# A change to a kernel

A Trainium2 kernel in raw Bass. Each change is traced through the code before it is run; then its result is given, and at the end why.

## The inputs

From the reference program:

~~~python
kernel_name = 'mk_flamingo_gated_d1_seqx_r8_b9fb14'
~~~

The reference program's inputs, by name, type and shape:

~~~text
x: float32 [128, 64, 128]
ctx_1024: float32 [128, 64, 128]
fside_Bx1xSxS2_0: float32 [128, 1, 64, 64]
g_xattn: float32 [1]
g_ffn: float32 [1]
L0_xattn_Wq: float32 [1024, 128]
L0_xattn_Wk: float32 [1024, 128]
L0_xattn_Wv: float32 [1024, 128]
L0_xattn_Wo: float32 [128, 1024]
L0_ffn_Wg: float32 [128, 8]
L0_ffn_bg: float32 [8]
L0_ffn_W1: float32 [8, 128, 256]
L0_ffn_b1: float32 [8, 256]
L0_ffn_W2: float32 [8, 256, 128]
L0_ffn_b2: float32 [8, 128]
~~~

## The kernel

This version passes the check below. Parts that the changes do not touch are left out, as marked.

~~~python
from contextlib import ExitStack
import concourse.bass as bass
from concourse import mybir
F32 = mybir.dt.float32
F16 = mybir.dt.float16
I32 = mybir.dt.int32
ALU = mybir.AluOpType
ACT = mybir.ActivationFunctionType
AX = mybir.AxisListType
B, S, D = 128, 64, 128
H, DV = 16, 64
E, HID = 8, 256
EPS = 1e-5
P = 128
N = 512
NBANK = 8
NSCORE = 2
TILES = B // 2
GT = N // P
GB = N // S
GROUPS = B // GB
JG = H // 2
C = H * DV // P
CL = 4
HC = HID // P
WS = 32.0
NX, NX2, NPB = 4, 2, 3
U = 2 * P
CHUNKS = (4, 4, 4, 3, 1)
ENDS = [sum(CHUNKS[:k + 1]) for k in range(len(CHUNKS))]
CHUNK_OF = [k for k, m in enumerate(CHUNKS) for _ in range(m)]
CAP = [N * m for m in CHUNKS]
MAX_I = max(CAP) // U
MAX_TILES = 4 * max(CHUNKS) + 7
SLOTS_IN = (0, 1, 2, 0, 3)
ROWS = [E * max(CAP[k] for k in range(len(CHUNKS)) if SLOTS_IN[k] == i) + 8 * U for i in range(4)]
ZERO_STEP = 1024
ZEROED = [(i, n) for i in range(4) for n in range(ROWS[i] * D // P // ZERO_STEP)]
UNITS = [k for k, m in enumerate(CHUNKS) for _ in range(4 * m + 7)]
FIRST_UNIT = [UNITS.index(k) for k in range(len(CHUNKS))]
LAST_UNIT = [FIRST_UNIT[k] + UNITS.count(k) - 1 for k in range(len(CHUNKS))]
NW, NR, NG = 6, 3, 4
B1_AT, B2_AT, WPACK = HID + HC * D, HID + HC * D + HC, HID + HC * D + HC + D
W1H_AT, W1L_AT, W2H_AT, W2L_AT = 0, HID, 2 * HID, 2 * HID + HC * D
def unit_steps():
    ready = [GB * (e + 2) + 1 for e in ENDS]
    steps = []
    for n, k in enumerate(UNITS):
        window = ready[k + 1] - ready[k] if k + 1 < len(ready) and ENDS[k] + 2 < GROUPS else 1
        at = ready[k] + (n - FIRST_UNIT[k]) * window // UNITS.count(k)
        steps.append(max(at, steps[-1] + 1) if steps else at)
    return steps
def combine_steps():
    steps = []
    for idx in range(GROUPS * GT):
        at = UNIT_STEP[LAST_UNIT[CHUNK_OF[idx // GT]]] + 5
        steps.append(max(at, steps[-1] + 1) if steps else at)
    return steps
UNIT_STEP = unit_steps()
COMBINE_STEP = combine_steps()
FIRST, LAST = -GB, COMBINE_STEP[-1] + 4
def within(i, n):
    return 0 <= i < n
def unit_at(s):
    return UNIT_STEP.index(s) if s in UNIT_STEP else None
def combine_at(s):
    return COMBINE_STEP.index(s) if s in COMBINE_STEP else None
def three_passes(e, dst, lhs, rhs, start=True, stop=True):
    e.matmul(dst, lhs[0], rhs[0], start=start, stop=False, skip_group_check=True)
    e.matmul(dst, lhs[0], rhs[1], start=False, stop=False, skip_group_check=True)
    return e.matmul(dst, lhs[1], rhs[0], start=False, stop=stop, skip_group_check=True)
def flamingo_block(nc, x, ctx, mask, g_xattn, g_ffn, Wq, Wk, Wv, Wo, Wg, bg, W1, b1, W2, b2, out):
    stack = ExitStack()
    with stack:
        def sb(name, shape, dt=F32):
            return stack.enter_context(nc.sbuf_tensor(name, shape, dt))
        def sem(name):
            return stack.enter_context(nc.semaphore(name))
# ... lines 79 to 87 left out
        aH, aL = (sb(f"a{p}", [P, H, D], F16) for p in "HL")
# ... lines 89 to 101 left out
        shift = sb("shift", [P, 2, GT])
# ... lines 103 to 105 left out
        xtH, xtL = (sb(f"xt{p}", [P, 2, N], F16) for p in "HL")
        ctH, ctL = (sb(f"ct{p}", [P, 2, N], F16) for p in "HL")
        qH, qL = (sb(f"q{p}", [P, 2, JG, GB, 2, S], F16) for p in "HL")
# ... lines 109 to 148 left out
        def as_f32(tensor, pattern):
            return tensor.rearrange(pattern).bitcast(F32)
# ... lines 151 to 162 left out
        slot_xtH, slot_xtL = (sb(f"slot_xt{p}", [P, 2, U], F16) for p in "HL")
        hidH, hidL = (sb(f"hid{p}", [P, 2, HC * U], F16) for p in "HL")
        x2_back = sb("x2_back", [P, 2, GT, D])
        q_bytes = [as_f32(q[:, :, :, :, :, :], "p a b c d e -> p (a b c d e)") for q in (qH, qL)]
        wq_raw = q_bytes[0][0:DV, 0:2048].rearrange("p (h d) -> p h d", h=H)
        wk_raw = q_bytes[0][0:DV, 2048:4096].rearrange("p (h d) -> p h d", h=H)
        wv_raw = q_bytes[1][:, 0:1024].rearrange("p (c d) -> p c d", c=C)
        wo_raw = q_bytes[1][:, 1024:2048].rearrange("p (c d) -> p c d", c=C)
        wg_raw = q_bytes[1][:, 2176:2176 + E]
        bank = [stack.enter_context(nc.psum_tensor(f"bank{i}", [P, N], F32)) for i in range(NBANK)]
        w_dram = nc.dram_tensor("expert_weights", (E, P, WPACK), F32).ap()
        x2_dram = nc.dram_tensor("x2_rows", (B, S, D), F32).ap()
        slots = [nc.dram_tensor(f"slots{i}", (ROWS[i], D), F32).ap() for i in range(4)]
        s_load = {name: sem(f"loaded_{name}") for name in (
            "Wq", "Wk", "Wv", "Wo", "Wg", "W1", "W2", "bg", "g_xattn", "g_ffn")}
        s_x = [sem(f"loaded_x{i}") for i in range(NX)]
        s_ctx = [sem(f"loaded_ctx{i}") for i in range(2)]
        s_mask = sem("loaded_mask")
        s_place = [[sem(f"placed_v{buf}{g2}") for g2 in range(2)] for buf in range(2)]
        s_w_dram = sem("weights_in_dram")
        s_zeroed = [sem(f"slots_zeroed{i}") for i in range(4)]
# ... lines 184 to 190 left out
        s_gather = [sem(f"gathered{i}") for i in range(NG)]
        s_wpe, s_xT, s_ctxT, s_x2T = sem("weights_pe"), sem("xT"), sem("ctxT"), sem("x2T")
        s_q, s_v, s_scores, s_pt, s_pv, s_wo = (sem(n) for n in ("q", "v", "scores", "pt", "pv", "wo"))
        s_logit, s_pos, s_slotT, s_hid, s_y = (sem(n) for n in ("logit", "positions", "slotT", "hid", "y"))
        s_wact, s_xT_high, s_ctxT_high = (sem(n) for n in ("weights_high", "xT_high", "ctxT_high"))
        s_q_high, s_v_high, s_exp, s_pt_high, s_pt_out, s_o_high = (
            sem(n) for n in ("q_high", "v_high", "exp", "pt_high", "pt_out", "o_high"))
        s_tanh, s_gate_exp, s_x2T_high, s_slot_high, s_relu, s_hid_high = (
            sem(n) for n in ("tanh", "gate_exp", "x2T_high", "slot_high", "relu", "hid_high"))
        s_wdve, s_scale = sem("weights_low"), sem("out_scale")
        s_xT_low, s_ctxT_low, s_x2T_low = sem("xT_low"), sem("ctxT_low"), sem("x2T_low")
        s_q_low = [sem(f"q_low{i}") for i in range(2)]
        s_v_low, s_max, s_shift, s_sum, s_inv, s_o_low, s_res = (
            sem(n) for n in ("v_low", "max", "shift", "sum", "inverse", "o_low", "residual"))
        s_marked, s_mask_in = sem("score_banks_marked"), sem("mask_in_bank")
        s_ln = [{k: sem(f"ln{w}_{k}") for k in ("stats", "aggr", "var", "shift", "rows")} for w in range(2)]
        s_logit_in, s_gt, s_eq, s_gmax, s_gshift = (sem(n) for n in ("logit_in", "gt", "eq", "gate_max", "gate_shift"))
        s_rank, s_picked, s_onehot, s_weighed, s_pexp, s_psum, s_pinv, s_weight = (
            sem(n) for n in ("rank", "picked", "onehot", "weighed", "pick_exp", "pick_sum", "pick_inv", "pick_weight"))
        s_count_new, s_count, s_place_at, s_slot_of, s_slot_f, s_slot = (
            sem(n) for n in ("count_new", "count", "place_at", "slot_of", "slot_f", "slot"))
        s_over, s_tiles_of, s_tiles_tri, s_tiles_before, s_tiles_to, s_passed, s_expert, s_passed_tiles, s_base, s_start, s_list = (
            sem(n) for n in ("over", "tiles_of", "tiles_tri", "tiles_before", "tiles_to", "passed", "tile_expert", "passed_tiles",
                             "tile_base", "tile_start", "tile_list"))
        s_slot_low, s_y_out, s_first, s_both = (sem(n) for n in ("slot_low", "y_out", "first_expert", "both_experts"))
        s_zero, s_ident, s_one, s_tri, s_half, s_vzero, s_tables = (
            sem(n) for n in ("ident_zero", "ident", "tri_one", "tri", "minus_half", "v_zero", "tables"))
        s_rstd = [sem(f"rstd{w}") for w in range(2)]
        s_pt_low, s_normal, s_before, s_above, s_hid_low = (
            sem(n) for n in ("pt_low", "normal", "rank_before", "rank_add", "hid_low"))
        def q_lowered(g, h):
            return s_q_low[h % 2], g * (H // 2) + h // 2 + 1
        def x_loaded(g):
            return s_x[g % NX], 16 * (g // NX + 1)
        def ctx_loaded(g):
            return s_ctx[g % 2], 16 * (g // 2 + 1)
        def placed(t, g2):
            return s_place[t % 2][g2], 64 * (t // 2 + 1)
        def x2_stored(g):
            return s_x2_out[g % 2], 16 * (g // 2 + 1)
        def scattered(g):
            return s_scatter[g % 2], 16 * 2 * GT * (g // 2 + 1)
        def unit_rows_in(n):
            return s_rows_in[n % NR], 16 * (n // NR + 1)
        def unit_weights_in(n):
            return s_w_in[n % NW], 16 * (n // NW + 1)
        def unit_stored(n):
            return s_y_stored[n % 2], 16 * (n // 2 + 1)
        score_bank, turn = bank[:NSCORE], bank[NSCORE:]
        taken, bank_of = [], {}
        def bk(*name):
            return bank_of[name]
        def evicted(name):
            kind, *at = name
            if kind == "Q":
                g, h = at
                return [(s_q_high, g * H + h + 1), q_lowered(g, h)]
            if kind == "V":
                return [(s_v_low, 2 * at[0] + at[1] + 1)]
            if kind == "PT":
                return [(s_pt_high, at[0] + 1), (s_pt_out, at[0] + 1)]
            if kind == "positions":
                g = at[0]
                counted = [(s_over, CHUNK_OF[g] + 1)] if g + 1 in ENDS else []
                return [(s_place_at, g + 1)] + counted
            counted = {"weights": s_wdve, "xT": s_xT_low, "ctxT": s_ctxT_low, "x2T": s_x2T_low,
                       "logit": s_logit_in, "PV": s_o_low, "Wo": s_res, "slotT": s_slot_low, "hid": s_relu, "y": s_y_out}
            return [(counted[kind], at[0] + 1)]
        def take_bank(*name):
            bank_of[name] = turn[len(taken) % len(turn)]
            taken.append(name)
            return evicted(taken[-1 - len(turn)]) if len(taken) > len(turn) else []
        block = stack.enter_context(nc.Block())
        @block.tensor
        def _(pe):
            def transposes(name, g, src, after, count):
                for freed in take_bank(name, g):
                    pe.wait_ge(*freed)
                pe.wait_ge(*after)
                for t in range(GT):
                    last = pe.transpose(bk(name, g)[:, t * P:(t + 1) * P], src[:, t, :], ident[:, :])
                last.then_inc(count, 1)
            def queries(g, h):
                for freed in take_bank("Q", g, h):
                    pe.wait_ge(*freed)
                if h == 0:
                    pe.wait_ge(s_xT_low, g + 1)
                if g == 0 and h % 4 == 0:
                    pe.wait_ge(s_wdve, h // 4 + 1)
                three_passes(pe, bk("Q", g, h)[:, :], (aH[:, h, :], aL[:, h, :]),
                             (xtH[:, g % 2, :], xtL[:, g % 2, :])).then_inc(s_q, 1)
            def values(t, g2):
                g, i = t // GT, t % GT
                for freed in take_bank("V", t, g2):
                    pe.wait_ge(*freed)
                if i == 0:
                    pe.wait_ge(s_ctxT_low, g + 1)
                if t == 0:
                    pe.wait_ge(s_wdve, H // 4 + 2)
                three_passes(pe, bk("V", t, g2)[:, :], [c[:, g % 2, i * P:(i + 1) * P] for c in (ctH, ctL)],
                             [w[:, g2, :, :, :].rearrange("p a d c -> p (a d c)") for w in (wvH, wvL)]).then_inc(s_v, 1)
            def scores(b):
                g, i = b // GB, b % GB
                cols = slice(i * S, (i + 1) * S)
                pe.wait_ge(s_mask_in, b + 1)
                if i == 0:
                    pe.wait_ge(*q_lowered(g, H - 2))
                    pe.wait_ge(*q_lowered(g, H - 1))
                    pe.wait_ge(s_ctxT_low, g + 1)
                dst = score_bank[b % NSCORE]
                for jg in range(JG):
                    lhs = [q[:, g % 2, jg, i, :, :].rearrange("p a q -> p (a q)") for q in (qH, qL)]
                    last = three_passes(pe, dst[:, jg * S:(jg + 1) * S], lhs,
                                        (ctH[:, g % 2, cols], ctL[:, g % 2, cols]), start=False)
                last.then_inc(s_scores, 1)
            def transpose_probs(b):
                for freed in take_bank("PT", b):
                    pe.wait_ge(*freed)
                pe.wait_ge(s_normal, b + 1)
                p = prob[:, b % NPB, :, :].rearrange("p j k -> p (j k)")
                for j in range(4):
                    last = pe.transpose(bk("PT", b)[:, j * P:(j + 1) * P], p[:, j * P:(j + 1) * P], ident[:, :])
                last.then_inc(s_pt, 1)
            def probs_values(b):
                t = b // 2
                for freed in take_bank("PV", b):
                    pe.wait_ge(*freed)
                pe.wait_ge(s_pt_low, b + 1)
                pe.wait_ge(*placed(t, 0))
                pe.wait_ge(*placed(t, 1))
                for c in range(C):
                    cols = slice(c * S, (c + 1) * S)
                    lhs = [v[:, t % 2, b % 2, c // CL, :, :, c % CL].rearrange("p g d -> p (g d)") for v in (vdH, vdL)]
                    last = three_passes(pe, bk("PV", b)[:, cols], lhs, (ptH[:, b % 2, cols], ptL[:, b % 2, cols]))
                last.then_inc(s_pv, 1)
            def project_out(t):
                for freed in take_bank("Wo", t):
                    pe.wait_ge(*freed)
                if t == 0:
                    pe.wait_ge(s_wdve, H // 4 + 4)
                pe.wait_ge(s_o_low, 2 * t + 2)
                for c in range(C):
                    lhs = [o[:, t % 2, c, :, :].rearrange("p b q -> p (b q)") for o in (otH, otL)]
                    last = three_passes(pe, bk("Wo", t)[:, 0:D], lhs, (woH[:, c, :], woL[:, c, :]),
                                        start=(c == 0), stop=(c == C - 1))
                last.then_inc(s_wo, 1)
            def route(g):
                for freed in take_bank("logit", g):
                    pe.wait_ge(*freed)
                if g == 0:
                    pe.wait_ge(s_wdve, H // 4 + 5)
                pe.wait_ge(s_x2T_low, g + 1)
                for t in range(GT):
                    last = three_passes(pe, bk("logit", g)[:, t * E:(t + 1) * E],
                                        [half[:, t * P:(t + 1) * P] for half in (x2tH, x2tL)], (wgH[:, :], wgL[:, :]))
                last.then_inc(s_logit, 1)
            def positions(g):
                k = CHUNK_OF[g]
                first, last_of = g == ENDS[k] - CHUNKS[k], g + 1 == ENDS[k]
                for freed in take_bank("positions", g):
                    pe.wait_ge(*freed)
                pe.wait_ge(s_picked, g + 1)
                pe.wait_ge(s_count, g + 1)
                dst, chosen = bk("positions", g), picked16[:, g % 2]
                if last_of:
                    pe.matmul(dst[:, GT * E:(GT + 1) * E], ones16[:, :], count16[:, g % 2, :], start=True, stop=True)
                if not first:
                    pe.matmul(dst[:, 0:GT * E].rearrange("p (t e) -> p t e", t=GT), ones16[:, :],
                              count16[:, (g - 1) % 2, :].unsqueeze(1).to_broadcast([P, GT, E]),
                              start=True, stop=False, skip_group_check=True)
                for t in range(GT - 1):
                    pe.matmul(dst[:, (t + 1) * E:GT * E].rearrange("p (t e) -> p t e", e=E), ones16[:, :],
                              chosen[:, t, :].unsqueeze(1).to_broadcast([P, GT - 1 - t, E]),
                              start=(first and t == 0), stop=False, skip_group_check=True)
                pe.matmul(dst[:, 0:GT * E], before16[:, :], chosen.rearrange("p t e -> p (t e)"),
                          start=False, stop=True, skip_group_check=True).then_inc(s_pos, 1)
            def turn_slots(n):
                for freed in take_bank("slotT", n):
                    pe.wait_ge(*freed)
                pe.wait_ge(*unit_rows_in(n))
                for t in range(2):
                    last = pe.transpose(bk("slotT", n)[:, t * P:(t + 1) * P], slot_rows[:, n % NR, t, :], ident[:, :])
                last.then_inc(s_slotT, 1)
            def hidden(n):
                for freed in take_bank("hid", n):
                    pe.wait_ge(*freed)
                pe.wait_ge(*unit_weights_in(n))
                pe.wait_ge(s_slot_low, n + 1)
                w1 = w_ring16[:, n % NW, :]
                for c in range(HC):
                    cols = c * P
                    last = three_passes(pe, bk("hid", n)[:, c * U:(c + 1) * U],
                                        [w1[:, w + cols:w + cols + P] for w in (W1H_AT, W1L_AT)],
                                        [x[:, n % 2, :] for x in (slot_xtH, slot_xtL)])
                last.then_inc(s_hid, 1)
            def expert_out(n):
                for freed in take_bank("y", n):
                    pe.wait_ge(*freed)
                pe.wait_ge(s_hid_low, n + 1)
                w2 = w_ring16[:, n % NW, :]
                for t in range(2):
                    for c in range(HC):
                        at, cols = c * U + t * P, c * D
                        last = three_passes(pe, bk("y", n)[:, t * D:(t + 1) * D],
                                            [h[:, n % 2, at:at + P] for h in (hidH, hidL)],
                                            [w2[:, w + cols:w + cols + D] for w in (W2H_AT, W2L_AT)],
                                            start=(c == 0), stop=(c == HC - 1))
                last.then_inc(s_y, 1)
# ... lines 399 to 412 left out
            for k, (what, raw) in enumerate((("Wv", wv_raw), ("Wo", wo_raw))):
                pe.wait_ge(s_load[what], 16)
                for n in range(C // CL):
                    at = H // 4 + 2 * k + n
                    for freed in take_bank("weights", at):
                        pe.wait_ge(*freed)
                    for i in range(4):
                        last = pe.transpose(bk("weights", at)[:, i * P:(i + 1) * P], raw[:, 4 * n + i, :], ident[:, :])
                    last.then_inc(s_wpe, 1)
            transposes("xT", 0, xhat, (s_ln[0]["rows"], 1), s_xT)
            for s in range(FIRST, LAST):
                g, i = s // GB, s % GB
                sooner = 2 if s < 0 else 0
                if within(g + 1, GROUPS):
                    queries(g + 1, 2 * i)
                if within(s // 2, TILES):
                    values(s // 2, s % 2)
                if within(g + 1, GROUPS):
                    queries(g + 1, 2 * i + 1)
                if i == 0 and within(g - 2, GROUPS):
                    route(g - 2)
                if unit_at(s) is not None:
                    turn_slots(unit_at(s))
                if within(s, B):
                    scores(s)
                if within(s - 2, B):
                    transpose_probs(s - 2)
                if unit_at(s - 1) is not None:
                    hidden(unit_at(s - 1))
                if i == 2 and within(g - 2, GROUPS):
                    positions(g - 2)
                if within(s - 3, B):
                    probs_values(s - 3)
                if s % 2 == 1 and within((s - 5) // 2, TILES):
                    project_out((s - 5) // 2)
                if unit_at(s - 2) is not None:
                    expert_out(unit_at(s - 2))
                if i == 6 and within(g + 2, GROUPS):
                    transposes("xT", g + 2, xhat, (s_ln[0]["rows"], g + 3), s_xT)
                if i == 6 - sooner and within(g + 1, GROUPS):
                    transposes("ctxT", g + 1, ctx_raw[:, (g + 1) % 2], ctx_loaded(g + 1), s_ctxT)
                if i == 7 and within(g - 1, GROUPS):
                    transposes("x2T", g - 1, x2hat[:, (g - 1) % 2], (s_ln[1]["rows"], g), s_x2T)
        @block.scalar
        def _(act):
            def queries_high(g, h):
                act.wait_ge(s_q, g * H + h + 1)
                if h == 0 and g >= 2:
                    act.wait_ge(s_scores, GB * (g - 1))
                if h == 0 and g == 0:
                    act.wait_ge(s_wdve, H // 4 + 5)
                j, h2, g2 = h // 4, h % 4 // 2, h % 2
                act.activation(qH[:, g % 2, 2 * j + g2, :, h2, :], bk("Q", g, h)[:, :].rearrange("p (b q) -> p b q", b=GB),
                               ACT.Copy).then_inc(s_q_high, 1)
            def transposed_high(name, g, high, after, freed, count):
                act.wait_ge(after, g + 1)
                if freed is not None:
                    act.wait_ge(*freed)
                act.activation(high, bk(name, g)[:, :], ACT.Copy).then_inc(count, 1)
            def ln_rows(w, g, src, dst, freed):
                act.wait_ge(s_ln[w]["shift"], g + 1)
                if freed is not None:
                    act.wait_ge(*freed)
                for t in range(GT):
                    last = act.activation(dst[:, t, :], src[:, t, :], ACT.Identity, bias=shift[:, w, t:t + 1],
                                          scale=rstd[:, w, t:t + 1])
                last.then_inc(s_ln[w]["rows"], 1)
            def mask_into_bank(b):
                g, i = b // GB, b % GB
                if b == 0:
                    act.wait_ge(s_marked, 1)
                if i == 0:
                    act.wait_ge(s_mask, 32 * (g + 1))
                if b >= NSCORE:
                    act.wait_ge(s_shift, b - NSCORE + 1)
                act.activation(score_bank[b % NSCORE][:, :].rearrange("p (j k) -> p j k", j=JG),
                               mask_raw[:, g % 2, i, :].unsqueeze(1).to_broadcast([P, JG, S]),
                               ACT.Copy, scale=WS).then_inc(s_mask_in, 1)
            def slots_high(n):
                act.wait_ge(s_slotT, n + 1)
                if n >= 2:
                    act.wait_ge(s_hid, n - 1)
                act.activation(slot_xtH[:, n % 2, :], bk("slotT", n)[:, 0:U], ACT.Copy).then_inc(s_slot_high, 1)
            def hidden_relu(n):
                act.wait_ge(s_hid, n + 1)
                if n >= 2:
                    act.wait_ge(s_hid_low, n - 1)
                for c in range(HC):
                    cols = slice(c * U, (c + 1) * U)
                    last = act.activation(hid[:, n % 2, cols], bk("hid", n)[:, cols], ACT.Relu,
                                          bias=w_ring[:, n % NW, B1_AT + c:B1_AT + c + 1], scale=1.0 / WS)
                last.then_inc(s_relu, 1)
            def hidden_high(n):
                act.wait_ge(s_relu, n + 1)
                if n >= 2:
                    act.wait_ge(s_y, n - 1)
                act.activation(hidH[:, n % 2, :], hid[:, n % 2, :], ACT.Copy).then_inc(s_hid_high, 1)
            def expert_weights_high(what, at, half):
                some = slice(half * E // 2, (half + 1) * E // 2)
                act.wait_ge(s_load[what], 16)
                act.activation(halves16[:, some, at:at + HID], raw[:, some, :], ACT.Copy, scale=WS).then_inc(s_wact, 1)
            ln_rows(0, 0, x_raw[:, 0], xhat[:, :, :], None)
            for n in range(H // 4):
                act.wait_ge(s_wpe, n + 1)
                act.activation(aH[:, 4 * n:4 * n + 4, :].rearrange("p h d -> p (h d)"), bk("weights", n)[:, :],
                               ACT.Copy, scale=WS).then_inc(s_wact, 1)
            for n in range(2):
                at = H // 4 + n
                act.wait_ge(s_wpe, at + 1)
                act.activation(wvH[:, :, n, :, :], bk("weights", at)[:, :].rearrange("p (c g d) -> p g d c", c=CL, g=2),
                               ACT.Copy, scale=WS).then_inc(s_wact, 1)
            for n in range(2):
                at = H // 4 + 2 + n
                act.wait_ge(s_wpe, at + 1)
                act.activation(woH[:, 4 * n:4 * n + 4, :], bk("weights", at)[:, :].rearrange("p (c d) -> p c d", c=4),
                               ACT.Copy, scale=WS).then_inc(s_wact, 1)
            act.wait_ge(s_load["Wg"], 16)
            act.activation(wgH[:, :], wg_raw, ACT.Copy, scale=WS).then_inc(s_wact, 1)
            transposed_high("xT", 0, xtH[:, 0, :], s_xT, None, s_xT_high)
            for s in range(FIRST, LAST):
                g, i = s // GB, s % GB
                sooner = 2 if s < 0 else 0
                if within(g + 1, GROUPS):
                    queries_high(g + 1, 2 * i)
                if within(s // 2, TILES):
                    t, g2 = s // 2, s % 2
                    act.wait_ge(s_v, s + 1)
                    if t:
                        act.wait_ge(*placed(t - 1, g2))
                    act.activation(vH[:, g2, :, :, :].rearrange("p a d c -> p (a d c)"), bk("V", t, g2)[:, :],
                                   ACT.Copy).then_inc(s_v_high, 1)
                if within(s - 1, B):
                    p = prob[:, (s - 1) % NPB, :, :]
                    act.wait_ge(s_shift, s)
                    act.activation(p, p, ACT.Exp, scale=1.0 / WS).then_inc(s_exp, 1)
                if within(s + 1, B):
                    mask_into_bank(s + 1)
                if within(g + 1, GROUPS):
                    queries_high(g + 1, 2 * i + 1)
                if unit_at(s) is not None:
                    slots_high(unit_at(s))
                if within(s - 2, B):
                    b = s - 2
                    act.wait_ge(s_pt, b + 1)
                    if b >= 2:
                        act.wait_ge(s_pv, b - 1)
                    act.activation(ptH[:, b % 2, :], bk("PT", b)[:, :], ACT.Copy).then_inc(s_pt_high, 1)
                    if b >= 2:
                        act.wait_ge(s_pt_low, b - 1)
                    act.activation(pt[:, b % 2, :], bk("PT", b)[:, :], ACT.Copy).then_inc(s_pt_out, 1)
                if unit_at(s - 1) is not None:
                    hidden_relu(unit_at(s - 1))
                if within(s - 3, B):
# ... lines 566 to 568 left out
                    if t >= 2:
                        act.wait_ge(s_wo, t - 1)
                    act.activation(otH[:, t % 2, :, b % 2, :], bk("PV", b)[:, :].rearrange("p (c q) -> p c q", c=C),
                                   ACT.Copy).then_inc(s_o_high, 1)
                if unit_at(s - 1) is not None:
                    hidden_high(unit_at(s - 1))
                if i == 7 and within(g - 1, GROUPS):
                    transposed_high("x2T", g - 1, x2tH[:, :], s_x2T, (s_logit, g - 1) if g >= 2 else None, s_x2T_high)
                if i == 6 and within(g + 2, GROUPS):
                    transposed_high("xT", g + 2, xtH[:, g % 2, :], s_xT, (s_q, H * (g + 1)) if g >= 0 else None, s_xT_high)
                if i == 6 - sooner and within(g + 1, GROUPS):
                    if g >= 1:
                        act.wait_ge(s_v, 2 * GT * g)
                    transposed_high("ctxT", g + 1, ctH[:, (g + 1) % 2, :], s_ctxT,
                                    (s_scores, GB * g) if g >= 1 else None, s_ctxT_high)
                if s == 1:
                    act.wait_ge(s_load["g_xattn"], 16)
                    act.wait_ge(s_load["g_ffn"], 16)
                    act.activation(tanh_gates[:, :], gates[:, :], ACT.Tanh).then_inc(s_tanh, 1)
# ... lines 588 to 599 left out
        def _(dve):
            def weights_low(n, dst, src, high):
                dve.wait_ge(s_wact, n + 1)
                dve.scalar_tensor_tensor(dst, src, WS, high, ALU.mult, ALU.subtract).then_inc(s_wdve, 1)
            def ln_stats(w, g, src, after):
                if g:
                    dve.wait_ge(s_ln[w]["rows"], g)
                dve.wait_ge(*after)
                for t in range(GT):
                    last = dve.bn_stats(stats[:, w, t, :], src[:, t, :])
                last.then_inc(s_ln[w]["stats"], 1)
            def ln_aggr(w, g):
                dve.wait_ge(s_ln[w]["stats"], g + 1)
                for t in range(GT):
                    last = dve.bn_aggr(meanvar[:, w, t, :], stats[:, w, t, :])
                last.then_inc(s_ln[w]["aggr"], 1)
            def ln_var(w, g):
                dve.wait_ge(s_ln[w]["aggr"], g + 1)
                dve.tensor_scalar(rstd[:, w], meanvar[:, w, :, 1], EPS, None, ALU.add).then_inc(s_ln[w]["var"], 1)
            def ln_shift(w, g):
                dve.wait_ge(s_rstd[w], g + 1)
                if g:
                    dve.wait_ge(s_ln[w]["rows"], g)
                dve.scalar_tensor_tensor(shift[:, w], meanvar[:, w, :, 0], -1.0, rstd[:, w], ALU.mult,
                                         ALU.mult).then_inc(s_ln[w]["shift"], 1)
            def queries_low(g, h):
                dve.wait_ge(s_q_high, g * H + h + 1)
                j, h2, g2 = h // 4, h % 4 // 2, h % 2
                at = (slice(None), g % 2, 2 * j + g2, slice(None), h2, slice(None))
                dve.tensor_tensor(qL[at], bk("Q", g, h)[:, :].rearrange("p (b q) -> p b q", b=GB), qH[at],
                                  ALU.subtract).then_inc(s_q_low[h % 2], 1)
            def transposed_low(name, g, low, high, after, count):
                dve.wait_ge(after, g + 1)
                dve.tensor_tensor(low, bk(name, g)[:, :], high, ALU.subtract).then_inc(count, 1)
            def softmax_src(b):
                return score_bank[b % NSCORE][:, :].rearrange("p (j k) -> p j k", j=JG)
            def experts_ranked(g):
                dve.wait_ge(s_logit, g + 1)
                if g == 0:
                    dve.wait_ge(s_load["bg"], 16)
# ... lines 640 to 652 left out
                dve.tensor_tensor(same[:, :, :, :], lj, li, ALU.is_equal).then_inc(s_eq, 1)
                dve.tensor_reduce(logit_max[:, :], logit[:, :, :], AX.X, ALU.max).then_inc(s_gmax, 1)
                dve.wait_ge(s_gmax, g + 1)
                dve.tensor_tensor(expo[:, :, :], logit[:, :, :], logit_max[:, :].unsqueeze(2).to_broadcast([P, GT, E]),
                                  ALU.subtract).then_inc(s_gshift, 1)
            def experts_picked(g):
                k = CHUNK_OF[g]
# ... lines 660 to 765 left out
            for s in range(FIRST, LAST):
# ... lines 767 to 770 left out
                if s % 2 == 0 and within((s - 6) // 2, TILES):
# ... lines 772 to 781 left out
                    dve.scalar_tensor_tensor(x2[:, rg % NX2, ri, :], bk("Wo", t)[:, 0:D], out_scale[:, 0:1],
                                             x_raw[:, rg % NX, ri, :], ALU.mult, ALU.add).then_inc(s_res, 1)
                if ph == 7 and within(pg - 1, GROUPS):
                    transposed_low("x2T", pg - 1, x2tL[:, :], x2tH[:, :], s_x2T_high, s_x2T_low)
                if ph == 6 and within(pg + 2, GROUPS):
                    transposed_low("xT", pg + 2, xtL[:, pg % 2, :], xtH[:, pg % 2, :], s_xT_high, s_xT_low)
                if ph == 6 - was_sooner and within(pg + 1, GROUPS):
                    transposed_low("ctxT", pg + 1, ctL[:, (pg + 1) % 2, :], ctH[:, (pg + 1) % 2, :],
                                   s_ctxT_high, s_ctxT_low)
                if within(g + 1, GROUPS):
                    queries_low(g + 1, 2 * i)
                if within(s // 2, TILES):
                    t, g2 = s // 2, s % 2
                    dve.wait_ge(s_v_high, s + 1)
                    dve.tensor_tensor(vL[:, g2, :, :, :].rearrange("p a d c -> p (a d c)"), bk("V", t, g2)[:, :],
                                      vH[:, g2, :, :, :].rearrange("p a d c -> p (a d c)"),
                                      ALU.subtract).then_inc(s_v_low, 1)
                if unit_at(s - 3) is not None:
                    n = unit_at(s - 3)
                    dve.wait_ge(s_y, n + 1)
                    if n >= 2:
                        dve.wait_ge(*unit_stored(n - 2))
                    dve.scalar_tensor_tensor(y_rows[:, n % 2], bk("y", n)[:, 0:2 * D].rearrange("p (t d) -> p t d", t=2),
                                             1.0 / WS, w_ring[:, n % NW, B2_AT:B2_AT + D].unsqueeze(1).to_broadcast([P, 2, D]), ALU.mult,
                                             ALU.add).then_inc(s_y_out, 1)
                if within(s - 1, B):
                    b = s - 1
                    dve.wait_ge(s_exp, b + 1)
                    if b >= NPB:
                        dve.wait_ge(s_inv, b - NPB + 1)
                    dve.tensor_reduce(row_sum[:, b % NPB, :], prob[:, b % NPB, :, :], AX.X, ALU.add).then_inc(s_sum, 1)
                if within(g + 1, GROUPS):
                    queries_low(g + 1, 2 * i + 1)
                if unit_at(s) is not None:
                    n = unit_at(s)
                    dve.wait_ge(s_slot_high, n + 1)
                    dve.tensor_tensor(slot_xtL[:, n % 2, :], bk("slotT", n)[:, 0:U], slot_xtH[:, n % 2, :],
                                      ALU.subtract).then_inc(s_slot_low, 1)
                if within(s, B):
                    dve.wait_ge(s_scores, s + 1)
                    if s >= NPB:
                        dve.wait_ge(s_shift, s - NPB + 1)
                    dve.tensor_reduce(row_max[:, s % NPB, :], softmax_src(s), AX.X, ALU.max).then_inc(s_max, 1)
                if within(s - 1, B):
                    b = s - 1
                    dve.wait_ge(s_sum, b + 1)
                    if b >= NPB:
                        dve.wait_ge(s_normal, b - NPB + 1)
                    dve.reciprocal(row_inv[:, b % NPB, :], row_sum[:, b % NPB, :]).then_inc(s_inv, 1)
                if within(s, B):
                    dve.wait_ge(s_max, s + 1)
                    if s >= NPB:
                        dve.wait_ge(s_pt, s - NPB + 1)
                    dve.tensor_tensor(prob[:, s % NPB, :, :], softmax_src(s),
                                      row_max[:, s % NPB, :].unsqueeze(2).to_broadcast([P, JG, S]),
                                      ALU.subtract).then_inc(s_shift, 1)
                if combine_at(s - 2) is not None:
                    idx = combine_at(s - 2)
# ... lines 840 to 845 left out
                if within(s - 3, B):
# ... lines 847 to 849 left out
                    dve.tensor_tensor(otL[:, t % 2, :, b % 2, :], bk("PV", b)[:, :].rearrange("p (c q) -> p c q", c=C),
                                      otH[:, t % 2, :, b % 2, :], ALU.subtract).then_inc(s_o_low, 1)
                if combine_at(s - 2) is not None:
                    idx = combine_at(s - 2)
# ... lines 854 to 895 left out
        def _(pool):
            def reciprocal_root(w, g):
                pool.wait_ge(s_ln[w]["var"], g + 1)
                pool.tensor_tensor(rstd[:, w], rstd[:, w], minus_half[:, :], ALU.pow).then_inc(s_rstd[w], 1)
            def scatter(g, t, pick):
                k = CHUNK_OF[g]
                if t == 0 and pick == 0:
                    pool.wait_ge(s_slot, g + 1)
                    if g == ENDS[k] - CHUNKS[k]:
# ... lines 905 to 907 left out
                        else:
                            pool.wait_ge(s_zeroed[SLOTS_IN[k]], 16 * sum(1 for i, _ in ZEROED if i == SLOTS_IN[k]))
                pool.indirect_dma_start(slots[SLOTS_IN[k]], bass.IndirectOffsetOnAxis(ap=slot[:, g, pick, t:t + 1], axis=0),
                                        x2hat[:, g % 2, t, :],
                                        None).then_inc(s_scatter[g % 2], 16)
            def gather(idx, pick):
                g, t = idx // GT, idx % GT
                k = CHUNK_OF[g]
                if pick == 0:
                    if idx >= NG:
                        pool.wait_ge(s_both, idx - NG + 1)
                    if g == ENDS[k] - CHUNKS[k] and t == 0:
                        pool.wait_ge(*unit_stored(LAST_UNIT[k] - 1))
                        pool.wait_ge(*unit_stored(LAST_UNIT[k]))
                pool.indirect_dma_start(got[:, idx % NG, pick, :], None, slots[SLOTS_IN[k]],
                                        bass.IndirectOffsetOnAxis(ap=slot[:, g, pick, t:t + 1], axis=0)
                                        ).then_inc(s_gather[idx % NG], 16)
# ... lines 925 to 950 left out
            for s in range(FIRST, LAST):
                g, i = s // GB, s % GB
                sooner = 2 if s < 0 else 0
                if unit_at(s - 2) is not None:
# ... lines 955 to 958 left out
                    pool.tensor_tensor(hidL[:, n % 2, :], hid[:, n % 2, :], hidH[:, n % 2, :],
                                       ALU.subtract).then_inc(s_hid_low, 1)
                if within(s - 2, B):
                    b = s - 2
                    pool.wait_ge(s_pt_high, b + 1)
                    pool.wait_ge(s_pt_out, b + 1)
                    pool.tensor_tensor(ptL[:, b % 2, :], pt[:, b % 2, :], ptH[:, b % 2, :],
                                       ALU.subtract).then_inc(s_pt_low, 1)
                if within(s - 1, B):
                    b = s - 1
                    p = prob[:, b % NPB, :, :]
                    pool.wait_ge(s_inv, b + 1)
                    pool.tensor_tensor(p, p, row_inv[:, b % NPB, :].unsqueeze(2).to_broadcast([P, JG, S]),
                                       ALU.mult).then_inc(s_normal, 1)
# ... lines 973 to 993 left out
        def _(sp):
            def load_x(g):
                if g >= NX:
                    sp.wait_ge(s_res, GT * (g - NX + 1))
                sp.dma_start(x_raw[:, g % NX, :, :],
                             x[GB * g:GB * (g + 1)].rearrange("(t b) q d -> (b q) t d", b=2)).then_inc(s_x[g % NX], 16)
            def load_ctx(g):
                if g >= 2:
                    sp.wait_ge(s_ctxT, g - 1)
                sp.dma_start(ctx_raw[:, g % 2, :, :],
                             ctx[GB * g:GB * (g + 1)].rearrange("(t b) q d -> (b q) t d", b=2)).then_inc(s_ctx[g % 2], 16)
            def load_mask(g):
                if g >= 2:
                    sp.wait_ge(s_mask_in, GB * (g - 1))
                if g >= 1:
                    sp.wait_ge(s_mask, 32 * g)
                for half in range(2):
                    sp.dma_start(mask_raw[half * S:(half + 1) * S, g % 2, :, :],
                                 mask[GB * g:GB * (g + 1), 0].rearrange("b q k -> q b k")).then_inc(s_mask, 16)
            def put_x2(g):
                sp.wait_ge(s_res, GT * (g + 1))
                sp.dma_start(x2_dram[GB * g:GB * (g + 1)].rearrange("(t b) q d -> (b q) t d", b=2),
                             x2[:, g % NX2]).then_inc(s_x2_out[g % 2], 16)
            def get_x2(g):
                if g >= 2:
                    sp.wait_ge(s_store[g % 2], 16 * (g // 2))
                sp.wait_ge(*x2_stored(g))
                sp.dma_start(x2_back[:, g % 2],
                             x2_dram[GB * g:GB * (g + 1)].rearrange("(t b) q d -> (b q) t d", b=2)
                             ).then_inc(s_x2_back[g % 2], 16)
            def store(g):
                sp.wait_ge(s_both, GT * (g + 1))
                sp.dma_start(out[GB * g:GB * (g + 1)].rearrange("(t b) q d -> (b q) t d", b=2),
                             x2_back[:, g % 2]).then_inc(s_store[g % 2], 16)
            def listed(n, what, top):
                k = UNITS[n]
                j = n - FIRST_UNIT[k]
                return sp.value_load(tile_list[0:1, k % 3, what, j:j + 1], min_val=0, max_val=top)
            def slots_at(n):
                k = UNITS[n]
                at = listed(n, 0, ROWS[SLOTS_IN[k]] - U)
                return slots[SLOTS_IN[k]][bass.ds(at, U), :].rearrange("(t p) d -> p t d", p=P)
# ... lines 1036 to 1051 left out
            def store_unit(n):
                sp.wait_ge(s_y_out, n + 1)
                sp.dma_start(slots_at(n), y_rows[:, n % 2]).then_inc(s_y_stored[n % 2], 16)
            def load(name, dst, src):
                sp.dma_start(dst, src).then_inc(s_load[name], 16)
# ... lines 1057 to 1071 left out
            for s in range(FIRST, LAST):
# ... lines 1073 to 1080 left out
                if within(s // 2, TILES):
# ... lines 1082 to 1084 left out
                    if t >= 2:
                        sp.wait_ge(s_pv, 2 * t - 2)
                    sp.wait_ge(s_v_low, s + 1)
                    for src, dst in ((vH, vdH), (vL, vdL)):
                        for b2_ in range(2):
                            sp.dma_start(dst[g2 * S:(g2 + 1) * S, t % 2, b2_, :, g2].rearrange("p a d c -> p a (d c)"),
                                         src[b2_ * S:(b2_ + 1) * S, g2].rearrange("p a d c -> p a (d c)")
                                         ).then_inc(s_place[t % 2][g2], 16)
                if within(s, len(ZEROED)):
                    k, n = ZEROED[s]
# ... lines 1095 to 1103 left out
                if s == 5:
                    sp.wait_ge(s_wdve, H // 4 + 7)
                    load("W2", raw.rearrange("p e (c d) -> p e c d", c=HC), W2.rearrange("e (c p) d -> p e c d", p=P))
                if s == 11:
                    sp.wait_ge(s_wdve, H // 4 + 9)
                    sp.dma_start(w_dram[:, :, 0:2 * HID].rearrange("e p f -> p e f"),
                                 arena[:, 0:E * 2 * HID].rearrange("p (e f) -> p e f", e=E)).then_inc(s_w_dram, 16)
# ... lines 1111 to 1122 left out
_INS = ["x", "ctx_1024", "fside_Bx1xSxS2_0", "g_xattn", "g_ffn", "L0_xattn_Wq", "L0_xattn_Wk",
        "L0_xattn_Wv", "L0_xattn_Wo", "L0_ffn_Wg", "L0_ffn_bg", "L0_ffn_W1", "L0_ffn_b1",
        "L0_ffn_W2", "L0_ffn_b2"]
def kernel(**inputs):
# ... lines 1127 to 1132 left out
    for name in _INS:
        a = _np.ascontiguousarray(inputs[name])
        arrays[f"in_{name}"] = a
        args.append(nc.dram_tensor(f"in_{name}", a.shape, _mybir.dt.from_np(a.dtype), kind="ExternalInput").ap())
    out = nc.dram_tensor("out_x", (B, S, D), F32, kind="ExternalOutput").ap()
# ... lines 1138 to 1141 left out
~~~

## The check

Each version is built for the chip and then run in the instruction-level simulator with its race detector on. The run must end, and the outputs must be finite and agree with the reference within bounds. A version can fail by a data race, a semaphore race, a deadlock, NaN or inf, wrong values, a read of memory that it has not written, or a refusal by the build. The simulator fills memory that was never written with NaN and refuses most reads of bytes that still belong to an earlier tile. The race detector takes semaphore waits and drains, with what follows from them, as order. Queue order serves between TensorE's matmuls and transposes, except in the row-tile case below; on another engine it does not order a compute instruction's write after an earlier compute instruction's read, whatever the distance. It also counts as data races, when nothing orders them, two engines on one PSUM bank and 32-partition quadrant, reads included; two matmuls from different row tiles of one tiling mode into one bank and quadrant; and two Pool instructions in which different Q7 cores both read or both write the same 16 partitions, the cores being counted from each operand's start partition. A wait on an engine's compute instruction covers its earlier compute instructions. Most reads of SBUF or PSUM bytes last written under another tensor's name are refused, padding included.

## Change 1, to the kernel above

~~~diff
--- before.py
+++ after.py
@@ -169,7 +169,8 @@
         wv_raw = q_bytes[1][:, 0:1024].rearrange("p (c d) -> p c d", c=C)
         wo_raw = q_bytes[1][:, 1024:2048].rearrange("p (c d) -> p c d", c=C)
         wg_raw = q_bytes[1][:, 2176:2176 + E]
-        bank = [stack.enter_context(nc.psum_tensor(f"bank{i}", [P, N], F32)) for i in range(NBANK)]
+        bank = [stack.enter_context(nc.psum_tensor(f"bank{i}", [P, N], F32)) for i in range(NBANK - 2)]
+        head_pair = stack.enter_context(nc.psum_tensor("head_pair", [P, 2, N], F32))
         w_dram = nc.dram_tensor("expert_weights", (E, P, WPACK), F32).ap()
         x2_dram = nc.dram_tensor("x2_rows", (B, S, D), F32).ap()
         slots = [nc.dram_tensor(f"slots{i}", (ROWS[i], D), F32).ap() for i in range(4)]
@@ -199,9 +200,8 @@
             sem(n) for n in ("tanh", "gate_exp", "x2T_high", "slot_high", "relu", "hid_high"))
         s_wdve, s_scale = sem("weights_low"), sem("out_scale")
         s_xT_low, s_ctxT_low, s_x2T_low = sem("xT_low"), sem("ctxT_low"), sem("x2T_low")
-        s_q_low = [sem(f"q_low{i}") for i in range(2)]
-        s_v_low, s_max, s_shift, s_sum, s_inv, s_o_low, s_res = (
-            sem(n) for n in ("v_low", "max", "shift", "sum", "inverse", "o_low", "residual"))
+        s_q_low, s_v_low, s_max, s_shift, s_sum, s_inv, s_o_low, s_res = (
+            sem(n) for n in ("q_low", "v_low", "max", "shift", "sum", "inverse", "o_low", "residual"))
         s_marked, s_mask_in = sem("score_banks_marked"), sem("mask_in_bank")
         s_ln = [{k: sem(f"ln{w}_{k}") for k in ("stats", "aggr", "var", "shift", "rows")} for w in range(2)]
         s_logit_in, s_gt, s_eq, s_gmax, s_gshift = (sem(n) for n in ("logit_in", "gt", "eq", "gate_max", "gate_shift"))
@@ -218,8 +218,6 @@
         s_rstd = [sem(f"rstd{w}") for w in range(2)]
         s_pt_low, s_normal, s_before, s_above, s_hid_low = (
             sem(n) for n in ("pt_low", "normal", "rank_before", "rank_add", "hid_low"))
-        def q_lowered(g, h):
-            return s_q_low[h % 2], g * (H // 2) + h // 2 + 1
         def x_loaded(g):
             return s_x[g % NX], 16 * (g // NX + 1)
         def ctx_loaded(g):
@@ -242,9 +240,6 @@
             return bank_of[name]
         def evicted(name):
             kind, *at = name
-            if kind == "Q":
-                g, h = at
-                return [(s_q_high, g * H + h + 1), q_lowered(g, h)]
             if kind == "V":
                 return [(s_v_low, 2 * at[0] + at[1] + 1)]
             if kind == "PT":
@@ -270,15 +265,18 @@
                 for t in range(GT):
                     last = pe.transpose(bk(name, g)[:, t * P:(t + 1) * P], src[:, t, :], ident[:, :])
                 last.then_inc(count, 1)
-            def queries(g, h):
-                for freed in take_bank("Q", g, h):
-                    pe.wait_ge(*freed)
-                if h == 0:
+            def queries(g, i):
+                at = g * JG + i
+                if at:
+                    pe.wait_ge(s_q_low, at)
+                if i == 0:
                     pe.wait_ge(s_xT_low, g + 1)
-                if g == 0 and h % 4 == 0:
-                    pe.wait_ge(s_wdve, h // 4 + 1)
-                three_passes(pe, bk("Q", g, h)[:, :], (aH[:, h, :], aL[:, h, :]),
-                             (xtH[:, g % 2, :], xtL[:, g % 2, :])).then_inc(s_q, 1)
+                if g == 0 and i % 2 == 0:
+                    pe.wait_ge(s_wdve, i // 2 + 1)
+                for g2 in range(2):
+                    last = three_passes(pe, head_pair[:, g2, :], (aH[:, 2 * i + g2, :], aL[:, 2 * i + g2, :]),
+                                        (xtH[:, g % 2, :], xtL[:, g % 2, :]))
+                last.then_inc(s_q, 1)
             def values(t, g2):
                 g, i = t // GT, t % GT
                 for freed in take_bank("V", t, g2):
@@ -294,8 +292,7 @@
                 cols = slice(i * S, (i + 1) * S)
                 pe.wait_ge(s_mask_in, b + 1)
                 if i == 0:
-                    pe.wait_ge(*q_lowered(g, H - 2))
-                    pe.wait_ge(*q_lowered(g, H - 1))
+                    pe.wait_ge(s_q_low, JG * (g + 1))
                     pe.wait_ge(s_ctxT_low, g + 1)
                 dst = score_bank[b % NSCORE]
                 for jg in range(JG):
@@ -424,11 +421,9 @@
                 g, i = s // GB, s % GB
                 sooner = 2 if s < 0 else 0
                 if within(g + 1, GROUPS):
-                    queries(g + 1, 2 * i)
+                    queries(g + 1, i)
                 if within(s // 2, TILES):
                     values(s // 2, s % 2)
-                if within(g + 1, GROUPS):
-                    queries(g + 1, 2 * i + 1)
                 if i == 0 and within(g - 2, GROUPS):
                     route(g - 2)
                 if unit_at(s) is not None:
@@ -455,15 +450,15 @@
                     transposes("x2T", g - 1, x2hat[:, (g - 1) % 2], (s_ln[1]["rows"], g), s_x2T)
         @block.scalar
         def _(act):
-            def queries_high(g, h):
-                act.wait_ge(s_q, g * H + h + 1)
-                if h == 0 and g >= 2:
+            def queries_high(g, i):
+                act.wait_ge(s_q, g * JG + i + 1)
+                if i == 0 and g >= 2:
                     act.wait_ge(s_scores, GB * (g - 1))
-                if h == 0 and g == 0:
+                if i == 0 and g == 0:
                     act.wait_ge(s_wdve, H // 4 + 5)
-                j, h2, g2 = h // 4, h % 4 // 2, h % 2
-                act.activation(qH[:, g % 2, 2 * j + g2, :, h2, :], bk("Q", g, h)[:, :].rearrange("p (b q) -> p b q", b=GB),
-                               ACT.Copy).then_inc(s_q_high, 1)
+                j, h2 = i // 2, i % 2
+                act.activation(qH[:, g % 2, 2 * j:2 * j + 2, :, h2, :],
+                               head_pair[:, :, :].rearrange("p a (b q) -> p a b q", b=GB), ACT.Copy).then_inc(s_q_high, 1)
             def transposed_high(name, g, high, after, freed, count):
                 act.wait_ge(after, g + 1)
                 if freed is not None:
@@ -533,7 +528,7 @@
                 g, i = s // GB, s % GB
                 sooner = 2 if s < 0 else 0
                 if within(g + 1, GROUPS):
-                    queries_high(g + 1, 2 * i)
+                    queries_high(g + 1, i)
                 if within(s // 2, TILES):
                     t, g2 = s // 2, s % 2
                     act.wait_ge(s_v, s + 1)
@@ -547,8 +542,6 @@
                     act.activation(p, p, ACT.Exp, scale=1.0 / WS).then_inc(s_exp, 1)
                 if within(s + 1, B):
                     mask_into_bank(s + 1)
-                if within(g + 1, GROUPS):
-                    queries_high(g + 1, 2 * i + 1)
                 if unit_at(s) is not None:
                     slots_high(unit_at(s))
                 if within(s - 2, B):
@@ -575,7 +568,7 @@
                 if i == 7 and within(g - 1, GROUPS):
                     transposed_high("x2T", g - 1, x2tH[:, :], s_x2T, (s_logit, g - 1) if g >= 2 else None, s_x2T_high)
                 if i == 6 and within(g + 2, GROUPS):
-                    transposed_high("xT", g + 2, xtH[:, g % 2, :], s_xT, (s_q, H * (g + 1)) if g >= 0 else None, s_xT_high)
+                    transposed_high("xT", g + 2, xtH[:, g % 2, :], s_xT, (s_q, JG * (g + 1)) if g >= 0 else None, s_xT_high)
                 if i == 6 - sooner and within(g + 1, GROUPS):
                     if g >= 1:
                         act.wait_ge(s_v, 2 * GT * g)
@@ -622,12 +615,12 @@
                     dve.wait_ge(s_ln[w]["rows"], g)
                 dve.scalar_tensor_tensor(shift[:, w], meanvar[:, w, :, 0], -1.0, rstd[:, w], ALU.mult,
                                          ALU.mult).then_inc(s_ln[w]["shift"], 1)
-            def queries_low(g, h):
-                dve.wait_ge(s_q_high, g * H + h + 1)
-                j, h2, g2 = h // 4, h % 4 // 2, h % 2
-                at = (slice(None), g % 2, 2 * j + g2, slice(None), h2, slice(None))
-                dve.tensor_tensor(qL[at], bk("Q", g, h)[:, :].rearrange("p (b q) -> p b q", b=GB), qH[at],
-                                  ALU.subtract).then_inc(s_q_low[h % 2], 1)
+            def queries_low(g, i):
+                dve.wait_ge(s_q_high, g * JG + i + 1)
+                j, h2 = i // 2, i % 2
+                at = (slice(None), g % 2, slice(2 * j, 2 * j + 2), slice(None), h2, slice(None))
+                dve.tensor_tensor(qL[at], head_pair[:, :, :].rearrange("p a (b q) -> p a b q", b=GB), qH[at],
+                                  ALU.subtract).then_inc(s_q_low, 1)
             def transposed_low(name, g, low, high, after, count):
                 dve.wait_ge(after, g + 1)
                 dve.tensor_tensor(low, bk(name, g)[:, :], high, ALU.subtract).then_inc(count, 1)
@@ -789,7 +782,7 @@
                     transposed_low("ctxT", pg + 1, ctL[:, (pg + 1) % 2, :], ctH[:, (pg + 1) % 2, :],
                                    s_ctxT_high, s_ctxT_low)
                 if within(g + 1, GROUPS):
-                    queries_low(g + 1, 2 * i)
+                    queries_low(g + 1, i)
                 if within(s // 2, TILES):
                     t, g2 = s // 2, s % 2
                     dve.wait_ge(s_v_high, s + 1)
@@ -810,8 +803,6 @@
                     if b >= NPB:
                         dve.wait_ge(s_inv, b - NPB + 1)
                     dve.tensor_reduce(row_sum[:, b % NPB, :], prob[:, b % NPB, :, :], AX.X, ALU.add).then_inc(s_sum, 1)
-                if within(g + 1, GROUPS):
-                    queries_low(g + 1, 2 * i + 1)
                 if unit_at(s) is not None:
                     n = unit_at(s)
                     dve.wait_ge(s_slot_high, n + 1)
~~~

### Trace

**Step 1. Hunks in order.**
- Allocation: `bank` drops from 8 to 6 PSUM tensors; `head_pair` [P, 2, N] F32 is added.
- `s_q_low` becomes one semaphore; the `q_lowered` helper and the `"Q"` case of `evicted` go.
- PE `queries(g, i)`: six matmuls into both halves of `head_pair`, one increment of `s_q`, no `take_bank`.
- `scores`: one wait on `s_q_low`. The PE loop calls `queries` once per step.
- ACT `queries_high`: a pair copied into `qH`; the second call is removed; the `xT` guard counts `JG` per group.
- DVE `queries_low`: a pair into `qL`; the second call is removed.
- Indirectly, `turn = bank[NSCORE:]` has 4 banks instead of 6.

**Step 2. Do the tensors fit in PSUM, and are the operands legal?** Six banks of 2 KiB plus 4 KiB make 16 KiB per partition, exactly full. `head_pair[:, g2, :]` is 512 fp32, one bank per matmul, which meets the limit stated in the Trainium skill's PSUM page. The ACT and DVE reads span both banks. The Trainium skill's advanced-details page allows one instruction to read several PSUM banks. The view has free sizes (2, 8, 64), three free dims, and DVE takes just one PSUM input, since `qH` is in SBUF. Legal.

**Step 3. Is the head mapping kept?** Old head h went to `2*(h//4) + h%2`, with `h2 = h%4//2`. For i=3 the heads are 6 and 7: j=1, h2=1, destinations 2 and 3. Old: h=6 gives 2, h=7 gives 3, both with h2=1. For i=0: destinations 0 and 1, h2=0. For i=7: j=3, h2=1, destinations 6 and 7. The mapping is the same.

**Step 4. Reuse of `head_pair`.** `queries(g, i)` waits `s_q_low >= g*8+i`. At g=0, i=1 that is 1, the DVE subtract of pair 0, which itself waited `s_q_high >= 1`. PE's write is therefore after both reads. At g=15, i=7 the wait is 127, reached by the previous pair. ACT waits `s_q`, and DVE waits `s_q_high`, so no two engines meet in a bank. All increments of `s_q_low` come from DVE in order, so one semaphore suffices.

**Step 5. Other changed counts.** `scores` at g=0 waits 8, all pairs of the group. The xT overwrite waits `s_q >= 8*(g+1)`, all queries through group g. The weights for g=0 are waited at i=0,2,4,6 with values 1,2,3,4, covering heads 0, 4, 8 and 12. The `s_scores` guard and the guard for the raw weights under `qH` stay at i=0. These close.

**Step 6. Does the four-bank rotation keep every eviction ahead of its reuse in ordinary steps?** `take_bank` returns `evicted(taken[-5])`. Even s takes V, PT, PV; odd s takes V, PT, PV, Wo. For even s, `V(s)` waits for `V(s-1)`, `PT(s-2)` for `PT(s-3)`, and `PV(s-3)` for `PV(s-4)`, whose `s_o_low` belongs to DVE step s-1. For odd s, `V(s)` waits for Wo((s-7)/2), freed by `s_res` in DVE step s-1; `PT` waits for `V(s-1)`, `PV` for `PT(s-3)`, Wo for `PV(s-4)`. All of these are served by earlier steps.

**Step 7. What happens in crowded steps?** The steps of the units are needed. `ready` is 49, 81, 113, 137, 145. Chunk 0 has 23 units in a window of 32: 49, 50, 51, 53, 54, 55, 57, 58, 60, 61, 62, 64, 65, 67, 68, 69, 71, 72, 74 and so on. Chunk 1 is the same from 81. Chunk 2 has window 24, hence 113 to 135 without gaps.

A step with i=0 adds `logit`. At s=56 units 55 and 54 give: V, logit(5), PT, hid, PV, y. The take four after logit is y. At s=64 (units 64 and 62): V, logit(6), slotT, PT, PV, y; again y comes fourth. In both, PV(s-3) is already issued before PE waits for the logit.

At s=72 both 72 and 71 are units (indices 17 and 16), and g-2 = 7. The PE takes are V(72), logit(7), slotT(17), PT(70), hid(16), PV(69). For PV(69), `taken[-5]` is logit(7). So `probs_values(69)` first waits `s_logit_in >= 8`.

**Step 8. Who gives `s_logit_in` 8, and when?** DVE's routing of group 7, in or near `experts_ranked(7)`, after `dve.wait_ge(s_logit, g + 1)`. Its call site is left out. DVE's printed loop order in step 72 is residual, lows of the previous step, `queries_low`, `V`, the expert output with `s_y_out`, sums, `slot_low`, max, inverse, shift, then the subtract for b=69 with `s_o_low`, then a long omitted stretch, lines 854 to 895. The short gaps before that subtract are loop indices, waits for the residual, and insides of the combine block; the routing calls are most naturally in the long stretch after it.

If so, the cycle is:
- PE at PV(69) waits `s_logit_in >= 8`.
- DVE reaches that increment only after the `otL` subtract for b=69, which reads `otH` and `bk("PV", 69)`.
- ACT writes `otH` for b=69 only from PV(69), whose matmuls stand behind PE's wait.

The increment comes from a DVE instruction later in its queue, and PE issues nothing past its wait. No other engine increments it, so this is a cycle independent of timing.

**Step 9. Did the six-bank rotation have it?** There, after logit(7) came slotT, PT, hid, PV(69), Q, V(73): the sixth is V(73), in the next step. At s=120, without Q takes, it was slotT, PT, hid, PV, y, V(121), also the next step. The passing kernel never put a logit eviction in front of the same step's PV. The new one does at 72, and would again at 104, 120 and 128.

**Step 10. Positions and the transposes.** At i=2, after positions come PV, y, V and slotT at most in a busy step, the same non-Q distance as before where two Q takes stood between. `xT`, `ctxT` and `x2T` are lowered at the start of the next DVE step, ahead of anything needing PE's blocked takes. No earlier block appears there.

**Step 11. Weighing.** Data, mapping and `head_pair` ordering hold. The removal of two banks from `turn` tightens the rotation exactly where a step has logit, slotT, PT and hid before PV. The expected stop is at s=72, with PE, ACT and DVE waiting in a ring. The remaining doubt is the omitted call site of the routing: if it stood before the `otL` subtract, the ring would open. The forecast is a deadlock.

Verdict before the run: it deadlocks (chance of passing: 13 in 100).

### Result

The version deadlocked.

~~~text
DeadlockException: Deadlock detected!
simulate(): machine quiescent with 7 timeline(s) still parked — deadlock:
  Core 0: PE waits for DVE, DVE waits for ACT, ACT waits for PE.
  Core 0: PE is stuck at I-6941 (EventSemaphore, just before kernel.py:69): logit_in (Sem204) is 7 and must be >= 8. DVE I-20023 (TensorScalarPtr, kernel.py:637) would add 1, but comes 3 instructions after I-20018, where DVE is stuck; 8 more instructions would add to it.
  Core 0: DVE is stuck at I-20018 (TensorTensor, kernel.py:841): o_high (Sem172) is 69 and must be >= 70. ACT I-15908 (Activation, kernel.py:564) would add 1, but comes 1 instruction after I-15907, where ACT is stuck; 58 more instructions would add to it.
  Core 0: ACT is stuck at I-15907 (EventSemaphore, just before kernel.py:564): pv (Sem157) is 69 and must be >= 70. PE I-6966 (Matmult, kernel.py:71) would add 1, but comes 25 instructions after I-6941, where PE is stuck; 58 more instructions would add to it.
  Core 0: SP is stuck at I-25881 (EventSemaphore, just before kernel.py:1081): pv (Sem157) is 69 and must be >= 70. PE I-6966 (Matmult, kernel.py:71) would add 1, but comes 25 instructions after I-6941, where PE is stuck; 58 more instructions would add to it.
  Core 0: PL is stuck at I-23216 (TensorTensor, kernel.py:972): eq (Sem206) is 7 and must be >= 8. DVE I-20027 (TensorTensor, kernel.py:646) would add 1, but comes 6 instructions after I-20018, where DVE is stuck; 8 more instructions would add to it.
~~~

## Trying a fix

Steps 7 and 8 found it: PE's `logit_in` wait for 8 is `PV(69)` evicting `logit(7)`; DVE's `o_high` 70 and ACT's `pv` 70 close the ring. A repair must take `logit` behind the same step's `PV`, keeping both two-bank reads and four banks in `turn`.

~~~diff
--- before.py
+++ after.py
@@ -425,6 +425,4 @@
                 if within(s // 2, TILES):
                     values(s // 2, s % 2)
-                if i == 0 and within(g - 2, GROUPS):
-                    route(g - 2)
                 if unit_at(s) is not None:
                     turn_slots(unit_at(s))
@@ -439,4 +437,6 @@
                 if within(s - 3, B):
                     probs_values(s - 3)
+                if i == 0 and within(g - 2, GROUPS):
+                    route(g - 2)
                 if s % 2 == 1 and within((s - 5) // 2, TILES):
                     project_out((s - 5) // 2)
~~~

At s=72 `PV(69)` now evicts `V(72)`, and `logit(7)` evicts `slotT(17)`; both are lowered before DVE's `otL` subtract. The bank of `logit` is reused no earlier than the next step, after `PV` has let DVE go on. The risk is a second ring in the dense steps 113 to 135, where `positions` makes `PV` wait for `s_slot_low`, behind stores whose place is left out. That is the smaller likelihood, so a pass is expected. Chance of passing: 84 in 100.

The patched version passed the check.

The run confirms that `route(g - 2)` behind `probs_values` opens the ring and that the stores feared in steps 113 to 135 close no second one; the patched version was not run on a chip. It cures the fault and keeps the four-bank rotation and both pair reads. The word "must" before the patch is too strict: moving DVE's routing of the group ahead of the `otL` subtract would also take the awaited increment out from behind the work that PE's wait holds back. What it gives up is `route` ahead of PV: its matmuls now stand behind PV's waits too.

## Why change 1 failed

The deciding rule is what the message reports: each engine's queue stops at an unmet wait, and here the one increment that would meet PE's wait lies behind work that this wait holds back. Before the change, six banks in `turn` put the reuse of the logit bank at V(73), in the next step. A chip would hang too, since the cycle is in semaphore waits and does not depend on timing.

The trace in hindsight. The forecast was right. Steps 7 and 8 decided it, and both hold.

Step 8 rested on a guess about the left-out call site of the routing; the message settles it, placing the `s_logit_in` increment behind the stuck subtract. Step 10's "same non-Q distance" holds only where Q takes stood between; at s=122 there are none, and the distance shrinks from six takes to four, still reaching only the next step's slotT. The further stops named for 104, 120 and 128 were not reached by the failing version; the patched version passed through those steps.

To carry over. When a change takes banks out of a shared rotation, list the takes of every kind of step, crowded ones included, and check, for each, that the eviction it waits for does not sit behind work that needs this take or anything later in the same queue. Removing some takes does not compensate where those takes did not stand between the two.
